# A change to a kernel

A Trainium2 kernel in Tile for eight cores. Each change is traced through the code before it is run; then its result is given, and at the end why.

## The inputs

From the reference program:

~~~python
kernel_name = 'mk_conv_preact_d2_conv_nchw64_r2_238195'
~~~

The reference program's inputs, by name, type and shape, before any split over the cores:

~~~text
x: bfloat16 [4, 32, 128, 128]
L0_conv_W_in: bfloat16 [255, 32]
L0_conv_W_dw: bfloat16 [85, 1, 3, 3]
L0_conv_fft_weight: bfloat16 [85, 1, 1, 8, 5]
L0_conv_W_out: bfloat16 [32, 85]
L1_conv_W_in: bfloat16 [255, 32]
L1_conv_W_dw: bfloat16 [85, 1, 3, 3]
L1_conv_fft_weight: bfloat16 [85, 1, 1, 8, 5]
L1_conv_W_out: bfloat16 [32, 85]
~~~

## The kernel

This version passes the check below.

~~~python
import numpy as np
import ml_dtypes
import concourse.bass as bass
import concourse.tile as tile
from contextlib import ExitStack
from concourse import mybir
from concourse.libnrt import get_dma_mask_from_physical, logical_to_physical_core_id, PhysicalAddress
BF = mybir.dt.bfloat16
F32 = mybir.dt.float32
U32 = mybir.dt.uint32
AF = mybir.ActivationFunctionType
ALU = mybir.AluOpType
HID, DIM = 85, 32
GN_EPS = 1e-5
def input_shard_spec():
    return {"x": (("core_a", "core_b"), None, "hbm", None)}
def _dft():
    rows, widx = [], []
    hh, ww = np.meshgrid(np.arange(8), np.arange(8), indexing="ij")
    for v in range(5):
        for u in range(8):
            if v in (0, 4):
                if u > 4:
                    continue
                ids = [(u, v)] if u in (0, 4) else [(u, v), (8 - u, v)]
            else:
                ids = [(u, v)]
            ph = 2 * np.pi * (u * hh + v * ww) / 8
            c, s = np.cos(ph), np.sin(ph)
            for b in ((c,) if (v in (0, 4) and u in (0, 4)) else (c, s)):
                rows.append((b / np.linalg.norm(b)).reshape(64))
                widx.append(ids)
    F = np.array(rows)
    assert F.shape == (64, 64) and np.allclose(F @ F.T, np.eye(64))
    S = np.zeros((40, 64))
    for f, ids in enumerate(widx):
        for (u, v) in ids:
            S[u * 5 + v, f] += 1.0 / len(ids)
    return F, S
def _consts():
    F, S = _dft()
    A = np.zeros((8, 2, 8, 2, 64))
    for p in range(2):
        A[:, p, :, p, :] = F.reshape(64, 8, 8).transpose(1, 2, 0)
    A = A.reshape(128, 128)
    cb = np.zeros((128, 512))
    cb[:, 0:128] = np.eye(128)
    cb[:, 128:256] = A
    cb[:, 256:384] = A.T
    cb[0:40, 384:448] = S
    cb[0:40, 448:512] = S
    k = np.arange(128)
    cf = (k[:, None] % 32 == k[None, :] % 32).astype(np.float32) / 16384.0
    return cb.astype(ml_dtypes.bfloat16), cf
def _peer(arm, r):
    me = arm.logical
    phys = logical_to_physical_core_id(me - me % 8 + r, arm.node_id_4)
    pa = PhysicalAddress.from_phys(phys, node_id=arm.node_id_4)
    return dict(pid=pa.pnc, routing_id=pa.rid, dma_engine_mask=get_dma_mask_from_physical(arm.pa.phys, phys))
def _engines(mask):
    return bin(mask).count("1")
def kernel(tc, ins, outs):
    nc = tc.nc
    cb_np, cf_np = _consts()
    cb_d = nc.inline_tensor(cb_np, name="cb")
    cf_d = nc.inline_tensor(cf_np, name="cf")
    x, out = ins["x"], outs[0]
    ET = mybir.EngineType
    GROUPS = [list(range(8))]
    with ExitStack() as es:
        pool = es.enter_context(tc.sbuf_pool(name="c", bufs=1))
        work = es.enter_context(tc.sbuf_pool(name="w", bufs=4))
        psA = es.enter_context(tc.psum_pool(name="pa", bufs=4))
        psB = es.enter_context(tc.psum_pool(name="pb", bufs=4))
        es.enter_context(tc.manual_schedule(engines={ET.PE, ET.Activation, ET.DVE, ET.Pool}))
        XB0 = pool.tile([128, 2, 1024], BF, name="XB0")
        XP = [pool.tile([128, 18, 130], BF, name=f"XP{l}") for l in range(2)]
        XS = [pool.tile([128, 2, 2, 512], BF, name=f"XS{l}") for l in range(2)]
        XH = [pool.tile([128, 2, 2, 4, 128], BF, name=f"XH{l}") for l in range(2)]
        HX = [pool.tile([128, 128], BF, name=f"HX{l}") for l in range(2)]
        st = [pool.tile([128, 2, n], F32, name=f"st{n}") for n in (2, 4)]
        sx = [pool.tile([128, 2, n], F32, name=f"sx{n}") for n in (2, 4)]
        X2 = pool.tile([128, 2048], BF, name="X2")
        obuf = [pool.tile([128, 2, 4, n], BF, name=f"obuf{i}") for i, n in enumerate((1024, 512, 256, 256))]
        cb = pool.tile([128, 512], BF, name="cbs")
        comb = pool.tile([128, 128], F32, name="cfs")
        msk = pool.tile([128, 2], F32, name="msks")
        mhalf = pool.tile([128, 1], F32, name="mhalf")
        for kr in range(2):
            nc.sync.dma_start(out=XB0[:, kr, :], in_=x[0, :, :, :].rearrange("c (j k r) w -> k j c (r w)", j=4, k=2)[kr])
        def load(l, q):
            W_in, W_dw, W_ff, W_out = (ins[f"L{l}_conv_{n}"] for n in ("W_in", "W_dw", "fft_weight", "W_out"))
            win = pool.tile([HID, 3, DIM], BF, name=f"win{l}")
            q.dma_start(out=win[:], in_=W_in[:, :].rearrange("(t o) c -> o t c", t=3))
            wdw = pool.tile([HID, 9], BF, name=f"wdw{l}")
            nc.sync.dma_start(out=wdw[:], in_=W_dw[:, :, :, :].rearrange("o u a b -> o (u a b)"))
            wff = pool.tile([HID, 40], BF, name=f"wff{l}")
            nc.sync.dma_start(out=wff[:], in_=W_ff[:, :, :, :, :].rearrange("o u t a b -> o (u t a b)"))
            wou = pool.tile([DIM, HID], BF, name=f"wou{l}")
            nc.sync.dma_start(out=wou[:], in_=W_out[:, :])
            return win, wdw, wff, wou
        nc.sync.dma_start(out=cb[:], in_=cb_d[:])
        raw0 = load(0, nc.sync)
        one = pool.tile([128, 1], F32, name="one")
        nc.vector.memset(one[:], 0.0)
        nc.scalar.activation(out=one[:], in_=one[:], func=AF.Gelu)
        nc.sync.dma_start(out=comb[:], in_=cf_d[:])
        rows_j = x[0, :, :, :].rearrange("c (j r) w -> r j c w", j=4)
        nc.sync.dma_start(out=XP[0][32:128, 0, 1:129], in_=rows_j[15, 0:3])
        nc.sync.dma_start(out=XP[0][0:96, 17, 1:129], in_=rows_j[0, 1:4])
        raw1 = load(1, nc.sync)
        for l in range(2):
            nc.gpsimd.memset(HX[l][:].bitcast(U32), 0)
        nc.gpsimd.memset(mhalf[:], -0.5)
        I, A, AT, E = cb[:, 0:128], cb[:, 128:256], cb[:, 256:384], cb[0:40, 384:512]
        def bank(a=False):
            return psA.tile([128, 512], F32, name="cv") if a else psB.tile([128, 512], F32, name="b")
        def warm(n):
            pt = bank(True)
            for _ in range(n):
                nc.tensor.matmul(pt[:], I, cb[:], start=True, stop=True)
        def repeat(l, raw):
            rep = pool.tile([HID, 3, 4, DIM], BF, name=f"rep{l}")
            (nc.vector if l else nc.gpsimd).tensor_copy(out=rep[:], in_=raw[0][:].unsqueeze(2).broadcast_to([HID, 3, 4, DIM]))
            return rep
        def diagonal(l, raw):
            dia = pool.tile([HID, 9, HID], BF, name=f"dia{l}")
            for e, t0, t1 in ((nc.gpsimd, 0, 9),) if l else ((nc.gpsimd, 0, 4), (nc.vector, 4, 9)):
                e.tensor_tensor(out=dia[:, t0:t1], in0=I[0:HID, 0:HID].unsqueeze(1).broadcast_to([HID, t1 - t0, HID]),
                                in1=raw[1][:, t0:t1].unsqueeze(2).broadcast_to([HID, t1 - t0, HID]), op=ALU.mult)
            return dia
        def evac(o, i, dve):
            if dve:
                nc.vector.tensor_copy(out=o, in_=i)
            else:
                nc.scalar.activation(out=o, in_=i, func=AF.Copy)
        def weights_a(l, raw, rep):
            _, _, wff, wou = raw
            lt = [rep[:, t].rearrange("o g c -> o (g c)") for t in range(3)]
            r = {}
            pt = bank(True)
            for t in range(2):
                nc.tensor.matmul(pt[:, HID * t:HID * t + HID], lt[1 + t], I[0:HID, 0:HID], start=True, stop=True)
            nc.tensor.matmul(pt[0:HID, 200:200 + DIM], wou[:], I[0:DIM, 0:DIM], start=True, stop=True)
            nc.tensor.matmul(pt[0:40, 240:240 + HID], wff[:], I[0:HID, 0:HID], start=True, stop=True)
            wft = pool.tile([40, HID], BF, name=f"wft{l}")
            nc.vector.tensor_copy(out=wft[:], in_=pt[0:40, 240:240 + HID])
            r["wo"] = pool.tile([HID, DIM], BF, name=f"wo{l}")
            nc.vector.tensor_copy(out=r["wo"][:], in_=pt[0:HID, 200:200 + DIM])
            r["wfg"] = pool.tile([128, 2, HID], F32, name=f"wfg{l}")
            nc.scalar.activation(out=r["wfg"][:], in_=pt[:, 0:2 * HID].rearrange("p (t o) -> p t o", t=2), func=AF.Copy)
            r["dc"] = pool.tile([HID, 1], F32, name=f"dc{l}")
            nc.vector.tensor_copy(out=r["dc"][:], in_=wff[:, 0:1])
            r["wft"] = wft
            return r
        def weights_r(l, r):
            pt = bank(l == 0)
            nc.tensor.matmul(pt[:, 0:HID], E, r["wft"][:], start=True, stop=True)
            r["wr"] = pool.tile([128, HID], F32, name=f"wr{l}")
            nc.vector.tensor_copy(out=r["wr"][:], in_=pt[:, 0:HID])
        def weights_b(l, rep, dia, r):
            r["wc"] = pool.tile([128, 9, HID], F32, name=f"wc{l}")
            for t0, n in ((0, 4), (4, 5)):
                pt = bank(l == 0)
                nc.tensor.matmul(pt[:, 0:n * HID], rep[:, 0].rearrange("o g c -> o (g c)"), dia[:, t0:t0 + n].rearrange("o t k -> o (t k)"),
                                 start=True, stop=True)
                evac(r["wc"][:, t0:t0 + n], pt[:, 0:n * HID].rearrange("p (t o) -> p t o", o=HID), l == 1)
        def exchange(l, edges):
            n = 2 + 2 * l
            with tc.collective(replica_groups=GROUPS, shared_outs=[sx[l][:], HX[l][:]], sems=2, stream=f"pair{l}") as cc:
                for arm in tc.SwitchCoreId([ET.Pool]):
                    rank = arm.logical % 8
                    t = _peer(arm, rank ^ 1)
                    e = _engines(t["dma_engine_mask"])
                    cc.remote_dma(sx[l][:], st[l][:], remote_sem=cc.sems[1], **t)
                    for src, dst in edges(rank % 2):
                        cc.remote_dma(dst, src, remote_sem=cc.sems[0], **t)
                    if l == 0:
                        nc.gpsimd.memset(msk[:, 0:1], float(rank % 2))
                        nc.gpsimd.memset(msk[:, 1:2], float(1 - rank % 2))
                    cc.wait_inc(cc.sems[1], e, acquire=[sx[l][:]])
                    cc.wait_inc(cc.sems[0], len(edges(rank % 2)) * e, acquire=[HX[l][:]])
        def own_stats(l):
            n = 2 + 2 * l
            ps = bank()
            nc.tensor.matmul(ps[:, 0:2 * n], comb[:], st[l][:].rearrange("p a n -> p (a n)"), start=True, stop=False)
            return ps
        def affine(l, w, ps, mid_pe, mid_dve):
            n = 2 + 2 * l
            nc.tensor.matmul(ps[:, 0:2 * n], comb[:], sx[l][:].rearrange("p a n -> p (a n)"), start=False, stop=True)
            mid_pe()
            m = pool.tile([128, 2], F32, name=f"mm{l}")
            nc.vector.tensor_reduce(out=m[:], in_=ps[:, 0:2 * n].rearrange("p (a n) -> p a n", a=2), axis=mybir.AxisListType.X, op=ALU.add)
            v = pool.tile([128, 2], F32, name=f"vv{l}")
            nc.vector.scalar_tensor_tensor(out=v[:, 0:1], in0=m[:, 0:1], scalar=m[:, 0:1], in1=m[:, 1:2], op0=ALU.mult, op1=ALU.subtract, reverse1=True)
            nc.vector.tensor_scalar(out=v[:, 1:2], in0=v[:, 0:1], scalar1=0.0, scalar2=GN_EPS, op0=ALU.max, op1=ALU.add)
            s = pool.tile([128, 1], F32, name=f"sc{l}")
            nc.gpsimd.tensor_tensor(out=s[:], in0=v[:, 1:2], in1=mhalf[:], op=ALU.pow)
            mhl = pool.tile([128, 2], BF, name=f"mhl{l}")
            nc.vector.tensor_scalar(out=mhl[:, 0:1], in0=m[:, 0:1], scalar1=-1.0, scalar2=None, op0=ALU.mult)
            nc.vector.scalar_tensor_tensor(out=mhl[:, 1:2], in0=m[:, 0:1], scalar=-1.0, in1=mhl[:, 0:1], op0=ALU.mult, op1=ALU.subtract)
            mid_dve()
            wg = pool.tile([128, HID], BF, name=f"wge{l}")
            nc.scalar.activation(out=wg[:], in_=w["wfg"][:, 1], func=AF.Copy, scale=s[:])
            wf = pool.tile([128, HID], BF, name=f"wfe{l}")
            nc.vector.tensor_scalar(out=wf[:], in0=w["wfg"][:, 0], scalar1=s[:], scalar2=None, op0=ALU.mult)
            wc = pool.tile([128, 9, HID], BF, name=f"wce{l}")
            nc.scalar.activation(out=wc[:, 0:4], in_=w["wc"][:, 0:4], func=AF.Copy, scale=s[:])
            nc.vector.tensor_scalar(out=wc[:, 4:9], in0=w["wc"][:, 4:9], scalar1=s[:], scalar2=None, op0=ALU.mult)
            mp = pool.tile([128, 2], F32, name=f"mp{l}")
            nc.gpsimd.tensor_tensor(out=mp[:], in0=m[:, 0:1].broadcast_to([128, 2]), in1=msk[:], op=ALU.mult)
            for i, p0, row in ((0, 0, 0), (1, 96, 17)):
                nc.gpsimd.tensor_scalar(out=XP[l][p0:p0 + 32, row, 1:129], in0=HX[l][p0:p0 + 32, :],
                                        scalar1=msk[p0:p0 + 32, i:i + 1], scalar2=mp[p0:p0 + 32, 1 - i:2 - i], op0=ALU.mult, op1=ALU.add)
            nc.gpsimd.tensor_copy(out=XP[l][:, :, 0:130:129], in_=m[:, 0:1].unsqueeze(1).broadcast_to([128, 18, 2]))
            return dict(w, wfe=wf, wge=wg, wce=wc, mhl=mhl, m=m)
        def gate_bias(l, w):
            pb = bank()
            for i in range(2):
                nc.tensor.matmul(pb[0:HID, 0:1], w["wge"][0:32, :], w["mhl"][0:32, i:i + 1], start=(i == 0), stop=(i == 1), tile_position=(0, 0))
            w["bg"] = pool.tile([HID, 1], F32, name=f"bg{l}")
            nc.vector.tensor_copy(out=w["bg"][:], in_=pb[0:HID, 0:1])
        def conv_bias(l, w):
            pb = bank(True)
            nc.tensor.matmul(pb[0:HID, 0:2], w["wfe"][0:32, :], w["mhl"][0:32, :], start=True, stop=True, tile_position=(0, 0))
            for t in range(9):
                nc.tensor.matmul(pb[0:HID, 2:4], w["wce"][0:32, t, :], w["mhl"][0:32, :], start=(t == 0), stop=(t == 8), tile_position=(0, 0))
            pc = pool.tile([HID, 2], F32, name=f"pc{l}")
            nc.vector.tensor_reduce(out=pc[:], in_=pb[0:HID, 0:4].rearrange("p (a b) -> p a b", b=2), axis=mybir.AxisListType.X, op=ALU.add)
            w["bc"] = pool.tile([HID, 1], F32, name=f"bc{l}")
            nc.vector.scalar_tensor_tensor(out=w["bc"][:], in0=pc[:, 0:1], scalar=w["dc"][:], in1=pc[:, 1:2], op0=ALU.mult, op1=ALU.add)
        xts = {}
        def trans_a(l, g, a=False):
            kr, hh = g
            p0 = bank(a)
            for s in range(4):
                nc.tensor.matmul(p0[:, 128 * s:128 * s + 128], XS[l][:, kr, hh, 128 * s:128 * s + 128], I, start=True, stop=True)
            xt = xts[l, g] = work.tile([128, 4, 128], BF, name="xt")
            evac(xt[:].rearrange("p s n -> p (s n)"), p0[:], False)
        def trans_b(l, g, a=False):
            kr, hh = g
            xt = xts[l, g]
            p1 = bank(a)
            for s in range(4):
                nc.tensor.matmul(p1[:, 128 * s:128 * s + 128], xt[:, s, :], A, start=True, stop=True)
            evac(XH[l][:, kr, hh].rearrange("p s n -> p (s n)"), p1[:], False)
        def halves(l, g):
            return l == 1 and g[0] == 1
        def gate_mix(l, w, g, ge, v2, pair):
            a, b = g
            other = [j for j in range(4) if j not in pair]
            pts = [bank() for _ in range(4)]
            for j in pair:
                P = slice(32 * j, 32 * j + 32)
                rhs = XS[l][P, a, b, :] if not halves(l, g) else XS[1][P, a].rearrange("p h (s r w) -> p r (h s) w", s=4, w=16)[:, 4 * b:4 * b + 4]
                o = pts[j][0:HID, :] if not halves(l, g) else pts[j][0:HID, :].rearrange("p (r s w) -> p r s w", r=4, w=16)
                nc.tensor.matmul(o, w["wge"][P, :], rhs, start=True, stop=True, tile_position=(32 * j, 0))
            for s in range(4):
                for j in other:
                    nc.tensor.matmul(pts[j][:, HID * s:HID * s + HID], XH[l][32 * j:32 * j + 32, a, b, s, :], w["wfe"][32 * j:32 * j + 32, :],
                                     start=True, stop=True, tile_position=(32 * j, 0))
            for j in pair:
                nc.scalar.activation(out=ge[:, j, :], in_=pts[j][0:HID, :], func=AF.Gelu, bias=w["bg"][:])
            for j in other:
                nc.vector.tensor_tensor(out=v2[:, j], in0=pts[j][:, 0:4 * HID].rearrange("p (s o) -> p s o", s=4),
                                        in1=w["wr"][:].unsqueeze(1).broadcast_to([128, 4, HID]), op=ALU.mult)
        def conv(l, w, g, cvs, taps):
            a, b = g
            for t in taps:
                dy, dx = t // 3, t % 3
                for j in range(4):
                    P = slice(32 * j, 32 * j + 32)
                    if not halves(l, g):
                        rhs = XP[l][P, 8 * a + dy:8 * a + dy + 8, 64 * b + dx:64 * b + dx + 64].rearrange("p r (s w) -> p s r w", w=16)
                        o = cvs[j][0:HID, :].rearrange("p (s r w) -> p s r w", s=4, w=16)
                    else:
                        rhs = XP[1][P, 8 * a + 4 * b + dy:8 * a + 4 * b + dy + 4, dx:dx + 128]
                        o = cvs[j][0:HID, :].rearrange("p (r w) -> p r w", w=128)
                    nc.tensor.matmul(o, w["wce"][P, t, :], rhs, start=(t == 0), stop=False, tile_position=(32 * j, 0))
        def inverse(l, w, g, cvs, v2s, ge, split=None):
            a, b = g
            fu = work.tile([HID, 4, 512], BF, name="fu")
            tm = work.tile([HID, 2, 512], BF, name="tm")
            def combine(j, c):
                if j % 2 == 0:
                    nc.vector.scalar_tensor_tensor(out=fu[:, j, c], in0=cvs[j][0:HID, c], scalar=w["bc"][:], in1=ge[:, j, c], op0=ALU.add, op1=ALU.mult)
                else:
                    nc.scalar.activation(out=tm[:, j // 2, c], in_=cvs[j][0:HID, c], func=AF.Identity, bias=w["bc"][:])
            def product(c, engines=(nc.vector, nc.vector)):
                for j, e in zip((1, 3), engines):
                    e.tensor_tensor(out=fu[:, j, c], in0=tm[:, j // 2, c], in1=ge[:, j, c], op=ALU.mult)
            for j in range(4):
                if not halves(l, g):
                    for s in range(4):
                        nc.tensor.matmul(cvs[j][0:HID, 128 * s:128 * s + 128], v2s[0][:, j, s, :], AT, start=False, stop=(s == 3))
                else:
                    o = cvs[j][0:HID, :].rearrange("p (r s w) -> p s r w", s=8, w=16)
                    for s in range(8):
                        nc.tensor.matmul(o[:, s], v2s[s // 4][:, j, s % 4, :], AT[:, 64 * b:64 * b + 64], start=False, stop=(s == 7))
                if not split:
                    combine(j, slice(0, 512))
            if not split:
                return fu, lambda: product(slice(0, 512))
            for c in split:
                for j in range(4):
                    combine(j, c)
                if c is not split[-1]:
                    product(c)
            return fu, lambda: product(split[-1])
        def wout(l, w, q, g, fu, c=slice(0, 512)):
            a, b = g
            po = bank()
            for j in range(4):
                nc.tensor.matmul(po[32 * j:32 * j + 32, c], w["wo"][:], fu[:, j, c], start=True, stop=True, tile_position=(0, 32 * j))
            if l == 0:
                nc.vector.scalar_tensor_tensor(out=XS[1][:, a, b, :], in0=po[:], scalar=1.0, in1=XS[0][:, a, b, :], op0=ALU.mult, op1=ALU.add,
                                               accum_out=st[1][:, 0, q:q + 1])
                strips = XS[1][:, a, b, :].rearrange("p (s r w) -> p r s w", s=4, w=16)
                nc.gpsimd.tensor_copy(out=XP[1][:, 1 + 8 * a:9 + 8 * a, 1 + 64 * b:65 + 64 * b].rearrange("p r (s w) -> p r s w", w=16), in_=strips)
                if a == 0:
                    nc.sync.dma_start(out=XP[1][0:96, 17, 1 + 64 * b:65 + 64 * b], in_=strips[32:128, 0])
                else:
                    nc.sync.dma_start(out=XP[1][32:128, 0, 1 + 64 * b:65 + 64 * b], in_=strips[0:96, 7])
            else:
                if halves(l, g):
                    r0, r1 = c.start // 128, c.stop // 128
                    row = 8 * a + 4 * b
                    o = X2[:, 128 * (row + r0):128 * (row + r1)].rearrange("p (r w) -> p r w", w=128)
                    i0, i1 = po[:, c].rearrange("p (r w) -> p r w", w=128), XP[1][:, 1 + row + r0:1 + row + r1, 1:129]
                else:
                    strips = lambda t: t.rearrange("p (s r w) -> p r s w", s=4, w=16)
                    o, i0, i1 = X2[:, 0:1024].rearrange("p (r s w) -> p r s w", r=8, w=16)[:, :, 4 * b:4 * b + 4], \
                        strips(po[:]), strips(XS[1][:, a, b, :])
                nc.vector.tensor_tensor(out=o, in0=i0, in1=i1, op=ALU.add)
        def square(q, g):
            jk = work.tile([128, 512], BF, name="jk")
            nc.scalar.activation(out=jk[:], in_=XS[1][:, g[0], g[1], :], func=AF.Square, accum_out=st[1][:, 1, q:q + 1])
        G = ((0, 0), (0, 1), (1, 0), (1, 1))
        def layer(l, w, jobs, before, after):
            ge, v2 = {}, {}
            def start(q, pair):
                if q not in ge:
                    ge[q] = work.tile([HID, 4, 512], BF, name="ge")
                    v2[q] = work.tile([128, 4, 4, HID], BF, name="v2")
                gate_mix(l, w, G[q], ge[q], v2[q], pair)
            first, second = (0, 1), (2, 3)
            start(0, first)
            conv_bias(l, w)
            prev = None
            stream = {0: {2: [(0, second)], 7: [(1, first)]}, 1: {1: [(1, second)], 6: [(2, first)]},
                      2: {1: [(2, second)], 5: [(3, first)]}, 3: {1: [(3, second)]}}
            if l == 1:
                stream[2][8] = stream[3].pop(1)
            for q, g in enumerate(G):
                at = dict(jobs.get(q, {}))
                for t, js in stream[q].items():
                    at[t] = [lambda j=j: start(*j) for j in js] + at.get(t, [])
                if q:
                    at[4] = at.get(4, []) + [lambda: wout(l, w, q - 1, G[q - 1], prev)] + ([lambda: square(q - 1, G[q - 1])] if l == 0 else [])
                cvs = [psA.tile([128, 512], F32, name="cv") for _ in range(4)]
                for t in range(9):
                    for f in at.get(t, []):
                        f()
                    conv(l, w, g, cvs, [t])
                for f in before[q]:
                    f()
                last = l == 1 and q == 3
                split = [slice(0, 256), slice(256, 512)] if last else None
                fu, rest = inverse(l, w, g, cvs, [v2[q]] if not halves(l, g) else [v2[2], v2[3]], ge[q], split)
                for f in after[q]:
                    f()
                if last:
                    wout(l, w, 3, g, fu, split[0])
                rest()
                prev = fu
                if last:
                    wout(l, w, 3, g, fu, split[1])
            if l == 0:
                wout(l, w, 3, G[3], prev)
                warm(3)
                square(3, G[3])
        rep0 = repeat(0, raw0)
        for kr in range(2):
            jk = work.tile([128, 1024], BF, name="jq")
            nc.scalar.activation(out=jk[:], in_=XB0[:, kr, :], func=AF.Square, accum_out=st[0][:, 1, kr:kr + 1])
            nc.vector.tensor_copy(out=XS[0][:, kr].rearrange("p h (s r w) -> p r (h s) w", s=4, w=16),
                                  in_=XB0[:, kr, :].rearrange("p (r s w) -> p r s w", s=8, w=16))
            jk = work.tile([128, 1024], BF, name="jr")
            nc.vector.tensor_scalar(out=jk[:], in0=XB0[:, kr, :], scalar1=1.0, scalar2=0.0, op0=ALU.mult, op1=ALU.add, accum_out=st[0][:, 0, kr:kr + 1])
        dia0 = diagonal(0, raw0)
        exchange(0, lambda odd: [(XB0[0:32, 0, 0:128], HX[0][96:128, :])] if odd else [(XB0[96:128, 1, 896:1024], HX[0][0:32, :])])
        warm(1)
        trans_a(0, G[0], True)
        w0 = weights_a(0, raw0, rep0)
        weights_b(0, rep0, dia0, w0)
        trans_a(0, G[1], True)
        ps0 = own_stats(0)
        trans_b(0, G[0], True)
        weights_r(0, w0)
        warm(1)
        for kr in range(2):
            nc.vector.tensor_copy(out=XP[0][:, 1 + 8 * kr:9 + 8 * kr, 1:129], in_=XB0[:, kr, :].rearrange("p (r w) -> p r w", w=128))
        rep1 = repeat(1, raw1)
        def peer0():
            trans_b(0, G[1], True)
            warm(2)
        w0 = affine(0, w0, ps0, peer0, lambda: None)
        gate_bias(0, w0)
        dia1 = diagonal(1, raw1)
        TA = lambda l, g: (lambda: trans_a(l, G[g]))
        TB = lambda l, g: (lambda: trans_b(l, G[g]))
        layer(0, w0, {}, [[TA(0, 2)], [TA(0, 3), TA(1, 0)], [TA(1, 1)], [TA(1, 2)]],
              [[TB(0, 2)], [TB(0, 3), TB(1, 0)], [TB(1, 1)], []])
        exchange(1, lambda odd: [(XP[1][0:32, 1, 1:129], HX[1][96:128, :])] if odd else [(XP[1][96:128, 16, 1:129], HX[1][0:32, :])])
        trans_a(1, G[3])
        w1 = weights_a(1, raw1, rep1)
        weights_b(1, rep1, dia1, w1)
        ps1 = own_stats(1)
        weights_r(1, w1)
        warm(3)
        w1 = affine(1, w1, ps1, lambda: warm(4), lambda: None)
        gate_bias(1, w1)
        layer(1, w1, {}, [[], [], [], []], [[TB(1, 2)], [TB(1, 3)], [], []])
        parts = ((0, 1024), (1024, 512), (1536, 256), (1792, 256))
        with tc.collective(replica_groups=GROUPS, shared_outs=[o[:] for o in obuf], sems=4, stream="gather") as cc:
            for arm in tc.SwitchCoreId([ET.Pool]):
                rank = arm.logical % 8
                if rank:
                    t = _peer(arm, 0)
                    for i, (c, n) in enumerate(parts):
                        for j in range(4):
                            cc.remote_dma(obuf[i][32 * (rank // 2):32 * (rank // 2) + 32, rank % 2, j], X2[32 * j:32 * j + 32, c:c + n],
                                          remote_sem=cc.sems[i], **t)
                else:
                    cc.wait_entry_barrier(synchronizes=[o[:] for o in obuf])
                    tot = 0
                    for r in range(1, 8):
                        src = logical_to_physical_core_id(arm.logical + r, arm.node_id_4)
                        tot += _engines(get_dma_mask_from_physical(src, arm.pa.phys))
                    for i, (c, n) in enumerate(parts):
                        dst = out[:, :, :, :].rearrange("b c (g r) w -> (b c) g (r w)", r=16)[:, :, c:c + n]
                        nc.gpsimd.dma_start(out=out[0, :, 0:64, :].rearrange("c (j r) w -> j c (r w)", j=4)[:, :, c:c + n], in_=X2[:, c:c + n])
                        cc.wait_inc(cc.sems[i], 4 * tot, acquire=[obuf[i][:]])
                        src = obuf[i][:].rearrange("p f j n -> p (f j) n")
                        nc.gpsimd.dma_start(out=dst[32:128], in_=src[32:128])
                        nc.gpsimd.dma_start(out=dst[0:32, 4:8], in_=src[0:32, 4:8])
~~~

## The check

Each version is built for the chip and then run in the instruction-level simulator with its race detector on. The run must end, and the outputs must be finite and agree with the reference within bounds. A version can fail by a data race, a semaphore race, a deadlock, NaN or inf, wrong values, a read of memory that it has not written, or a refusal by the build. The simulator fills memory that was never written with NaN and refuses most reads of bytes that still belong to an earlier tile. Tile gives a tile its slot at its first write; tiles of one tag take their slots in the order in which the code first writes them, while other ready work may be reordered; a deadlock over slots is found when the kernel is built. The race detector takes semaphore waits and drains, with what follows from them, as order. Queue order serves between TensorE's matmuls and transposes, except in the row-tile case below; on another engine it does not order a compute instruction's write after an earlier compute instruction's read, whatever the distance. It also counts as data races, when nothing orders them, two engines on one PSUM bank and 32-partition quadrant, reads included; two matmuls from different row tiles of one tiling mode into one bank and quadrant; and two Pool instructions in which different Q7 cores both read or both write the same 16 partitions, the cores being counted from each operand's start partition. A wait on an engine's compute instruction covers its earlier compute instructions. Most reads of SBUF or PSUM bytes last written under another tensor's name are refused, padding included.

## Change 1, to the kernel above

~~~diff
--- before.py
+++ after.py
@@ -39,9 +39,9 @@
     return F, S
 def _consts():
     F, S = _dft()
-    A = np.zeros((8, 2, 8, 2, 64))
+    A = np.zeros((2, 64, 2, 64))
     for p in range(2):
-        A[:, p, :, p, :] = F.reshape(64, 8, 8).transpose(1, 2, 0)
+        A[p, :, p, :] = F.T
     A = A.reshape(128, 128)
     cb = np.zeros((128, 512))
     cb[:, 0:128] = np.eye(128)
@@ -221,7 +221,7 @@
             w["bg"] = pool.tile([HID, 1], F32, name=f"bg{l}")
             nc.vector.tensor_copy(out=w["bg"][:], in_=pb[0:HID, 0:1])
         def conv_bias(l, w):
-            pb = bank(True)
+            pb = bank()
             nc.tensor.matmul(pb[0:HID, 0:2], w["wfe"][0:32, :], w["mhl"][0:32, :], start=True, stop=True, tile_position=(0, 0))
             for t in range(9):
                 nc.tensor.matmul(pb[0:HID, 2:4], w["wce"][0:32, t, :], w["mhl"][0:32, :], start=(t == 0), stop=(t == 8), tile_position=(0, 0))
@@ -252,8 +252,8 @@
             pts = [bank() for _ in range(4)]
             for j in pair:
                 P = slice(32 * j, 32 * j + 32)
-                rhs = XS[l][P, a, b, :] if not halves(l, g) else XS[1][P, a].rearrange("p h (s r w) -> p r (h s) w", s=4, w=16)[:, 4 * b:4 * b + 4]
-                o = pts[j][0:HID, :] if not halves(l, g) else pts[j][0:HID, :].rearrange("p (r s w) -> p r s w", r=4, w=16)
+                rhs = XS[l][P, a, b, :] if not halves(l, g) else XS[1][P, a].rearrange("p h (s r w) -> p r (h s) w", s=8, w=8)[:, 4 * b:4 * b + 4]
+                o = pts[j][0:HID, :] if not halves(l, g) else pts[j][0:HID, :].rearrange("p (r s w) -> p r s w", r=4, w=8)
                 nc.tensor.matmul(o, w["wge"][P, :], rhs, start=True, stop=True, tile_position=(32 * j, 0))
             for s in range(4):
                 for j in other:
@@ -271,8 +271,8 @@
                 for j in range(4):
                     P = slice(32 * j, 32 * j + 32)
                     if not halves(l, g):
-                        rhs = XP[l][P, 8 * a + dy:8 * a + dy + 8, 64 * b + dx:64 * b + dx + 64].rearrange("p r (s w) -> p s r w", w=16)
-                        o = cvs[j][0:HID, :].rearrange("p (s r w) -> p s r w", s=4, w=16)
+                        rhs = XP[l][P, 8 * a + dy:8 * a + dy + 8, 64 * b + dx:64 * b + dx + 64].rearrange("p r (s w) -> p s r w", w=8)
+                        o = cvs[j][0:HID, :].rearrange("p (s r w) -> p s r w", s=8, w=8)
                     else:
                         rhs = XP[1][P, 8 * a + 4 * b + dy:8 * a + 4 * b + dy + 4, dx:dx + 128]
                         o = cvs[j][0:HID, :].rearrange("p (r w) -> p r w", w=128)
@@ -289,16 +289,21 @@
             def product(c, engines=(nc.vector, nc.vector)):
                 for j, e in zip((1, 3), engines):
                     e.tensor_tensor(out=fu[:, j, c], in0=tm[:, j // 2, c], in1=ge[:, j, c], op=ALU.mult)
-            for j in range(4):
-                if not halves(l, g):
-                    for s in range(4):
-                        nc.tensor.matmul(cvs[j][0:HID, 128 * s:128 * s + 128], v2s[0][:, j, s, :], AT, start=False, stop=(s == 3))
-                else:
-                    o = cvs[j][0:HID, :].rearrange("p (r s w) -> p s r w", s=8, w=16)
-                    for s in range(8):
-                        nc.tensor.matmul(o[:, s], v2s[s // 4][:, j, s % 4, :], AT[:, 64 * b:64 * b + 64], start=False, stop=(s == 7))
+            hv = halves(l, g)
+            for j0 in (0, 2):
+                for ph in range(2):
+                    for s in range(8 if hv else 4):
+                        for h in range(2):
+                            j, H = j0 + (h ^ ph), slice(64 * h, 64 * h + 64)
+                            if hv:
+                                o, r = cvs[j][0:HID, :].rearrange("p (r s w) -> p s r w", s=16, w=8)[:, 2 * s + h], AT[H, 64 * h + 32 * b:64 * h + 32 * b + 32]
+                            else:
+                                o, r = cvs[j][0:HID, 128 * s + 64 * h:128 * s + 64 * h + 64], AT[H, H]
+                            nc.tensor.matmul(o, v2s[s // 4][H, j, s % 4, :], r, start=False, stop=(ph == 1 and s == (7 if hv else 3)),
+                                             tile_position=(64 * h, 0))
                 if not split:
-                    combine(j, slice(0, 512))
+                    combine(j0, slice(0, 512))
+                    combine(j0 + 1, slice(0, 512))
             if not split:
                 return fu, lambda: product(slice(0, 512))
             for c in split:
@@ -315,8 +320,8 @@
             if l == 0:
                 nc.vector.scalar_tensor_tensor(out=XS[1][:, a, b, :], in0=po[:], scalar=1.0, in1=XS[0][:, a, b, :], op0=ALU.mult, op1=ALU.add,
                                                accum_out=st[1][:, 0, q:q + 1])
-                strips = XS[1][:, a, b, :].rearrange("p (s r w) -> p r s w", s=4, w=16)
-                nc.gpsimd.tensor_copy(out=XP[1][:, 1 + 8 * a:9 + 8 * a, 1 + 64 * b:65 + 64 * b].rearrange("p r (s w) -> p r s w", w=16), in_=strips)
+                strips = XS[1][:, a, b, :].rearrange("p (s r w) -> p r s w", s=8, w=8)
+                nc.gpsimd.tensor_copy(out=XP[1][:, 1 + 8 * a:9 + 8 * a, 1 + 64 * b:65 + 64 * b].rearrange("p r (s w) -> p r s w", w=8), in_=strips)
                 if a == 0:
                     nc.sync.dma_start(out=XP[1][0:96, 17, 1 + 64 * b:65 + 64 * b], in_=strips[32:128, 0])
                 else:
@@ -328,63 +333,54 @@
                     o = X2[:, 128 * (row + r0):128 * (row + r1)].rearrange("p (r w) -> p r w", w=128)
                     i0, i1 = po[:, c].rearrange("p (r w) -> p r w", w=128), XP[1][:, 1 + row + r0:1 + row + r1, 1:129]
                 else:
-                    strips = lambda t: t.rearrange("p (s r w) -> p r s w", s=4, w=16)
-                    o, i0, i1 = X2[:, 0:1024].rearrange("p (r s w) -> p r s w", r=8, w=16)[:, :, 4 * b:4 * b + 4], \
+                    strips = lambda t: t.rearrange("p (s r w) -> p r s w", s=8, w=8)
+                    o, i0, i1 = X2[:, 0:1024].rearrange("p (r s w) -> p r s w", r=8, w=8)[:, :, 8 * b:8 * b + 8], \
                         strips(po[:]), strips(XS[1][:, a, b, :])
                 nc.vector.tensor_tensor(out=o, in0=i0, in1=i1, op=ALU.add)
         def square(q, g):
             jk = work.tile([128, 512], BF, name="jk")
             nc.scalar.activation(out=jk[:], in_=XS[1][:, g[0], g[1], :], func=AF.Square, accum_out=st[1][:, 1, q:q + 1])
         G = ((0, 0), (0, 1), (1, 0), (1, 1))
-        def layer(l, w, jobs, before, after):
-            ge, v2 = {}, {}
-            def start(q, pair):
-                if q not in ge:
-                    ge[q] = work.tile([HID, 4, 512], BF, name="ge")
-                    v2[q] = work.tile([128, 4, 4, HID], BF, name="v2")
-                gate_mix(l, w, G[q], ge[q], v2[q], pair)
-            first, second = (0, 1), (2, 3)
-            start(0, first)
-            conv_bias(l, w)
-            prev = None
-            stream = {0: {2: [(0, second)], 7: [(1, first)]}, 1: {1: [(1, second)], 6: [(2, first)]},
-                      2: {1: [(2, second)], 5: [(3, first)]}, 3: {1: [(3, second)]}}
-            if l == 1:
-                stream[2][8] = stream[3].pop(1)
-            for q, g in enumerate(G):
-                at = dict(jobs.get(q, {}))
-                for t, js in stream[q].items():
-                    at[t] = [lambda j=j: start(*j) for j in js] + at.get(t, [])
-                if q:
-                    at[4] = at.get(4, []) + [lambda: wout(l, w, q - 1, G[q - 1], prev)] + ([lambda: square(q - 1, G[q - 1])] if l == 0 else [])
-                cvs = [psA.tile([128, 512], F32, name="cv") for _ in range(4)]
-                for t in range(9):
-                    for f in at.get(t, []):
-                        f()
-                    conv(l, w, g, cvs, [t])
-                for f in before[q]:
-                    f()
-                last = l == 1 and q == 3
-                split = [slice(0, 256), slice(256, 512)] if last else None
-                fu, rest = inverse(l, w, g, cvs, [v2[q]] if not halves(l, g) else [v2[2], v2[3]], ge[q], split)
-                for f in after[q]:
-                    f()
-                if last:
-                    wout(l, w, 3, g, fu, split[0])
-                rest()
-                prev = fu
-                if last:
-                    wout(l, w, 3, g, fu, split[1])
-            if l == 0:
-                wout(l, w, 3, G[3], prev)
-                warm(3)
-                square(3, G[3])
+        def layer(l, w, plan):
+            ge, v2, fus = {}, {}, {}
+            for q, steps in enumerate(plan):
+                g = G[q]
+                cvs = None
+                for k in steps.split():
+                    n = int(k[1]) if len(k) > 1 else None
+                    if k[0] == "J":
+                        if n not in ge:
+                            ge[n] = work.tile([HID, 4, 512], BF, name="ge")
+                            v2[n] = work.tile([128, 4, 4, HID], BF, name="v2")
+                        gate_mix(l, w, G[n], ge[n], v2[n], (0, 1) if k[2] == "a" else (2, 3))
+                    elif k == "C":
+                        conv_bias(l, w)
+                    elif k == "I":
+                        split = [slice(0, 256), slice(256, 512)] if l == 1 and q == 3 else None
+                        fus[q] = inverse(l, w, g, cvs, [v2[q]] if not halves(l, g) else [v2[2], v2[3]], ge[q], split)
+                    elif k == "R":
+                        fus[q][1]()
+                    elif k[0] == "W":
+                        c = {"": slice(0, 512), "a": slice(0, 256), "b": slice(256, 512)}[k[2:]]
+                        wout(l, w, n, G[n], fus[n][0], c)
+                    elif k[0] == "S":
+                        square(n, G[n])
+                    elif k[0] == "A":
+                        trans_a(n, G[int(k[2])])
+                    elif k[0] == "B":
+                        trans_b(n, G[int(k[2])])
+                    elif k[0] == "w":
+                        warm(n)
+                    else:
+                        if k == "0":
+                            cvs = [psA.tile([128, 512], F32, name="cv") for _ in range(4)]
+                        conv(l, w, g, cvs, [int(k)])
         rep0 = repeat(0, raw0)
         for kr in range(2):
             jk = work.tile([128, 1024], BF, name="jq")
             nc.scalar.activation(out=jk[:], in_=XB0[:, kr, :], func=AF.Square, accum_out=st[0][:, 1, kr:kr + 1])
-            nc.vector.tensor_copy(out=XS[0][:, kr].rearrange("p h (s r w) -> p r (h s) w", s=4, w=16),
-                                  in_=XB0[:, kr, :].rearrange("p (r s w) -> p r s w", s=8, w=16))
+            nc.vector.tensor_copy(out=XS[0][:, kr].rearrange("p h (s r w) -> p r (h s) w", s=8, w=8),
+                                  in_=XB0[:, kr, :].rearrange("p (r s w) -> p r s w", s=16, w=8))
             jk = work.tile([128, 1024], BF, name="jr")
             nc.vector.tensor_scalar(out=jk[:], in0=XB0[:, kr, :], scalar1=1.0, scalar2=0.0, op0=ALU.mult, op1=ALU.add, accum_out=st[0][:, 0, kr:kr + 1])
         dia0 = diagonal(0, raw0)
@@ -407,10 +403,10 @@
         w0 = affine(0, w0, ps0, peer0, lambda: None)
         gate_bias(0, w0)
         dia1 = diagonal(1, raw1)
-        TA = lambda l, g: (lambda: trans_a(l, G[g]))
-        TB = lambda l, g: (lambda: trans_b(l, G[g]))
-        layer(0, w0, {}, [[TA(0, 2)], [TA(0, 3), TA(1, 0)], [TA(1, 1)], [TA(1, 2)]],
-              [[TB(0, 2)], [TB(0, 3), TB(1, 0)], [TB(1, 1)], []])
+        layer(0, w0, ["J0a 0 1 J0b 2 3 J1a 4 A02 5 6 7 J1b 8 C B02 I R A03",
+                      "0 J2a 1 2 3 4 5 J2b 6 7 8 I W0 R B03 S0",
+                      "0 J3a 1 2 3 4 5 J3b 6 7 8 A10 I W1 R B10 S1",
+                      "0 1 2 3 W2 S2 4 5 6 7 8 A11 I R B11 A12 W3 S3"])
         exchange(1, lambda odd: [(XP[1][0:32, 1, 1:129], HX[1][96:128, :])] if odd else [(XP[1][96:128, 16, 1:129], HX[1][0:32, :])])
         trans_a(1, G[3])
         w1 = weights_a(1, raw1, rep1)
@@ -420,7 +416,10 @@
         warm(3)
         w1 = affine(1, w1, ps1, lambda: warm(4), lambda: None)
         gate_bias(1, w1)
-        layer(1, w1, {}, [[], [], [], []], [[TB(1, 2)], [TB(1, 3)], [], []])
+        layer(1, w1, ["J0a 0 1 J0b 2 3 J1a 4 5 6 7 J1b 8 C B12 I R",
+                      "0 J2a 1 2 3 4 5 J2b 6 7 8 B13 I W0 R",
+                      "0 J3a 1 2 3 W1 4 5 J3b 6 7 8 I R",
+                      "0 1 2 3 W2 4 5 6 7 8 I W3a R W3b"])
         parts = ((0, 1024), (1024, 512), (1536, 256), (1792, 256))
         with tc.collective(replica_groups=GROUPS, shared_outs=[o[:] for o in obuf], sems=4, stream="gather") as cc:
             for arm in tc.SwitchCoreId([ET.Pool]):
~~~

### Trace

1. The diff, in order.
 - `_consts`: `A` becomes block diagonal over two 8x8 blocks, `[2,64,2,64]` reshaped to 128x128.
 - `conv_bias`: its bank moves from tag `cv` (psA) to `b` (psB).
 - `gate_mix`: `rhs` and `o` views for halves change to 8-wide strips.
 - `conv`: the strip view changes to `s=8, w=8`.
 - `inverse`: K=128 matmuls become K=64 matmuls at `tile_position=(64 * h, 0)` on banks `cvs[j]`; `combine` is now called in pairs.
 - `wout`: strip views change.
 - `layer`: rewritten to run a string plan.
 - `XS[0]` copy: strip view changes.
 - The two calls to `layer`: plan strings replace job lists. No semaphore or collective line is altered.

2. `A`. `F.T[k, f]` has k = 8*hh + ww. A 64-element block of `XS` under "(s r w)" with s=8, w=8 has index 8*r + w, so r meets hh and w meets ww. `trans_a` takes 128 columns, now two whole blocks, and `trans_b` multiplies by diag(F.T, F.T), giving rows ordered (p, f). `E` is S twice, the same (p, f) order, so `wr` lines up with `v2`. `cb[:, 256:384] = A.T` is diag(F, F). `AT[H, H]` is F in both blocks. The values agree.

3. `gate_mix` for halves. `XS[1][P, a]` is [32, 2, 512]; "p r (h s) w" gives [32, 8, 16, 8], and rows 4b..4b+3 give 4*16*8 = 512. `o` with r=4, w=8 has s=16, also 512. The shapes match. In `conv`, 64 columns split as s=8 by w=8, and `o` holds (s=8, r=8, w=8) = 512; these also match. In `wout` layer 1, `X2[:, 0:1024]` is r=8, s=16, w=8; strips 8b..8b+7 equal the 64 columns of half b. All are in bounds.

4. `conv_bias` in psB. Tag `b` has 4 slots and `gate_mix` takes all 4 at once. With `C` after `J1b`, the four banks of `J1b` are freed by the Gelu and multiply evacuations, which precede the bias evacuation in code order and need only `bg`, `ge` and `v2`. `bc` is made before `I` reads it. Does this close a slot cycle? No: nothing those evacuations need comes after `C`.

5. The plan parser. `J0a` gives n=0 and pair (0,1); `A02` gives layer 0, group 2; `W3a` selects columns 0:256; `0` allocates the four `cv` banks. Layer 0: `A02` and `B02` in q=0 precede `J2a` in q=1; `A03` and `B03` precede `J3a` in q=2. `A10` in q=2 follows `W0` in q=1; `A11` in q=3 follows `W1`; `A12` follows `W2`. `B10` and `B11` come before layer 1's `J0a` and `J1a`. Layer 1: `B12` precedes `J2a`, `B13` precedes `J3a`, and `J3b` precedes the `I` of q=2, which reads `v2[2]` and `v2[3]`. Each W comes after its R. `ge`, `v2`, `fu` and `xt` have 4 buffers. No read comes before its writer.

6. `inverse`, values. Non-halves: for s, h the output columns are 128s+64h to +64, the lhsT is `v2s[0][H, j, s, :]` with partitions 64h.., and rhs is `AT[H, H]`. Over ph and h each j gets both h once: j0 takes h=0 at ph=0 and h=1 at ph=1. Halves: the `o` view has s=16, and `[:, 2*s+h]` is [85, 4, 8] = 32 columns; rhs `AT[H, 64h+32b: +32]` is 32 columns, rows 4b..4b+3 of the block. The sum is complete and right.

7. `inverse`, row tiles. The order for j0=0, non-halves, by hand:
 - ph=0, s=0: h=0 (rows 0-63) into cvs[0]; h=1 (rows 64-127) into cvs[1].
 - ph=0, s=1 and s=2 repeat this; s=3: h=0 into cvs[0], then h=1 into cvs[1].
 - ph=1, s=0: j = 0 + (0^1) = 1, so h=0 into cvs[1]; then h=1 into cvs[0].
 - ph=1, s=3 ends with h=0 into cvs[1], h=1 into cvs[0].
 Within a phase the two row tiles hit different banks. Is the phase boundary ordered? The last matmul of ph=0 writes cvs[1], output partitions 0 to 84 (quadrants 0 to 2), from row tile 64; the very next one writes cvs[1], the same quadrants, from row tile 0. The columns are disjoint (448:512 against 0:64), but the rule goes by bank and quadrant.

8. Can anything order that pair? Both are 64-row tiles and write the same output partitions, 0 to 84, so the tiling mode is the same. The ph=1 matmul reads `v2s` and `AT`, and its siblings have already waited for those; no instruction of another engine stands between, because `combine` comes only after both phases. Queue order does not serve across row tiles. The Trainium skill, PSUM page, says that different row tiles must not access one bank at once, that software has to synchronise them, and that two such TensorE writes raise the collision (silently wrong sums at one or two columns). The framework gives two TensorE instructions queue order only and names this very case as not covered. The pair cvs[0], h=0 of ph=0 against h=1 of ph=1, is equally unordered. The question does not close.

9. Was this arrangement present before? The removed lines used all 128 rows for each matmul, one row tile, so no pair of row tiles met in a bank. `conv` keeps row tile 32j to cvs[j] alone, and `gate_mix` keeps j to `pts[j]`. The conv-to-inverse passage changes tiling mode (32 rows to 64), which the stated rule leaves out. The fault is therefore local to the new phase boundary, and it recurs for j0=2, for every q and in both layers.

10. Weighing. Layout, plan order, slots and values all close. The unordered writes in step 7 are issued back to back in the fixed PE order of the manual schedule, so they are met in the first `I` of layer 0 on any schedule. The forecast is a data race on a PSUM bank between two row tiles.

Verdict before the run: it fails with a data race (chance of passing: 10 in 100).

### Result

The version failed with a data race.

~~~text
concourse.bass_interp.WorkerRaceCondition: Worker process crashed during simulation: 1 (exit code 1), 2 (exit code 1), 3 (exit code 1), 4 (exit code 1), 5 (exit code 1), 6 (exit code 1), 7 (exit code 1)
Worker 1 raised bass_rust.PsumBankConflict: PSUM bank conflict (core 0): PE WRITE(cv_3363) and the earlier PE WRITE(cv_3363) both use PSUM bank 2, partitions 0-31, and nothing orders them: the earlier instruction is PE instruction #264 and engine PE is only synchronized with PE instructions through #210. PSUM collision: two Tensor Engine matmuls from different row tiles (stationary operands at SBUF partitions 64 and 0, tiling mode 64x128) write the same PSUM bank quadrant (partitions 0-84 and 0-84) without ordering. The PE array runs different row tiles of one tiling mode concurrently; on trn2 [cut]
Prior Instruction I-3495 :  PE Matmult out=[dt.float32@cv_3363_set+448:[[512, 85], [1, 64]]] in=[dt.bfloat16@cbs_126_set+33088:[[512, 64], [1, 64]], dt.bfloat16@v2_3343_set+87635:[[1360, 64], [1, 85]]] start_tensor_calc=False stop_tensor_calc=False tile_size=(64, 128) tile_position=(64, 0) ldweights=False  layer=timed_kernel
Current Instruction I-3496 :  PE Matmult out=[dt.float32@cv_3363_set:[[512, 85], [1, 64]]] in=[dt.bfloat16@cbs_126_set+256:[[512, 64], [1, 64]], dt.bfloat16@v2_3343_set+340:[[1360, 64], [1, 85]]] start_tensor_calc=False stop_tensor_calc=False tile_size=(64, 128) tile_position=(0, 0) ldweights=False  layer=timed_kernel
Prior Instruction Traceback:
File "kernel.py", line 406, in kernel
layer(0, w0, ["J0a 0 1 J0b 2 3 J1a 4 A02 5 6 7 J1b 8 C B02 I R A03",
File "kernel.py", line 360, in layer
fus[q] = inverse(l, w, g, cvs, [v2[q]] if not halves(l, g) else [v2[2], v2[3]], ge[q], split)
File "kernel.py", line 302, in inverse
nc.tensor.matmul(o, v2s[s // 4][H, j, s
~~~

## Trying a fix

Step 7, with step 8, found this: PE instruction #264 writes cv_3363 at +448 from row tile 64, the next writes it at +0 from row tile 0, and PE is synchronized only through #210. An engine can wait on PE, and PE on it, at each phase boundary.

~~~diff
--- before.py
+++ after.py
@@ -293,4 +293,7 @@
             for j0 in (0, 2):
                 for ph in range(2):
+                    if ph:
+                        sy = work.tile([HID, 2], F32, name="sy")
+                        nc.vector.tensor_copy(out=sy[:], in_=cvs[j0 + 1][0:HID, 0:512:511])
                     for s in range(8 if hv else 4):
                         for h in range(2):
~~~

Column 511 is written by the last matmul of phase 0 and column 0 by the first of phase 1, in both layouts. VectorE therefore waits for all of phase 0, and TensorE waits for VectorE; the same wait covers cvs[j0]. The scratch takes little SBUF and every wait follows code order. The risks are the simulator's treatment of a read inside an open accumulation group, and a value or plan fault that the race hid. Chance of passing: 82 in 100.

The patched version stopped with an error in the simulator.

~~~text
concourse.bass_interp.WorkerFailure: Worker process crashed during simulation: 1 (exit code 1), 2 (exit code 1), 3 (exit code 1), 4 (exit code 1), 5 (exit code 1), 6 (exit code 1), 7 (exit code 1), 8 (exit code 1)
Worker 1 raised RuntimeError: Attempt to read from psum tensor cv_3363 but that data is in the middle of an accumulation group.
(The other workers' errors are in this exception's `raised`, and on stderr.)
~~~

### A second try, on top of the first

The first try named the race rightly, but its patch fell short: the simulator stopped before the repair could be judged. `conv` opens the group of each `cvs[j]` at t == 0, and only the last matmul of ph == 1 in `inverse` has stop=True. The added copy read `cvs[j0 + 1]` between the phases, so it read cv_3363 in the middle of that group, which the message refuses. The round trip through VectorE can still serve, but over a bank with no open group. A small matmul after phase 0 writes a bank of tag `b` with start and stop, VectorE copies it out, and a second matmul overwrites it and must wait for that copy. The copy's wait covers the earlier PE instructions, and later ones in the queue follow the second matmul. This keeps both K=64 row tiles.

~~~diff
--- before.py
+++ after.py
@@ -294,6 +294,9 @@
                 for ph in range(2):
                     if ph:
-                        sy = work.tile([HID, 2], F32, name="sy")
-                        nc.vector.tensor_copy(out=sy[:], in_=cvs[j0 + 1][0:HID, 0:512:511])
+                        pt = bank()
+                        sy = work.tile([128, 2], F32, name="sy")
+                        nc.tensor.matmul(pt[:, 0:2], I, cb[:, 0:2], start=True, stop=True)
+                        nc.vector.tensor_copy(out=sy[:], in_=pt[:, 0:2])
+                        nc.tensor.matmul(pt[:, 0:2], I, cb[:, 0:2], start=True, stop=True)
                     for s in range(8 if hv else 4):
                         for h in range(2):
~~~

The copy now reads a finished group, and the overwrite makes TensorE wait for VectorE, which waited for a matmul behind all of phase 0. Each boundary takes one more slot of tag b, but every earlier user of that tag has its evacuation earlier in the code, so no slot cycle should arise. The scratch is small. What remains is a fault in the plan, the values or the tail that the earlier stops hid. Chance of passing: 83 in 100.

The patched version passed the check.

The pass confirms that a VectorE round trip through a closed bank orders the two phases while both K=64 row tiles stay; the patched version was not run on a chip. It cures the fault at both boundaries of each `inverse`. The second matmul of each `pt` is never read, so the last use of that slot is this matmul and not the copy; it too stands earlier in the code than any later user of the slot.

## Why change 1 failed

The deciding rule stands in the check text and on the Trainium skill's PSUM page: queue order does not order different row tiles of one tiling mode in one bank and quadrant. Before the change, `inverse` used one 128-row tile.

The first try showed a second rule: the simulator refuses a read of PSUM in the middle of an accumulation group. That page says that hardware allows such a read when it is synchronised.

A chip would be harmed by the failing version: the page measured error 1004 for such writes of four or more columns, and here each of the two writes has 64 (this kernel was not run).

The trace in hindsight. Step 7 decided it and names the very pair in the message; step 8 gives the rule.

Three side claims are false.
- Step 5, "Each W comes after its R": `W3a` precedes `R` in "I W3a R W3b". It is safe because `inverse` has already called `product(c)` for columns 0:256.
- Step 4, "need only `bg`, `ge` and `v2`": the multiply also reads `w["wr"]`, made earlier by `weights_r`.
- Step 2, "giving rows ordered (p, f)": in `trans_b` these are columns of `p1`; they become partitions only in `gate_mix`.

The pass of the patched version bears out steps 2 to 6 in their conclusions on values, plan order and slots.

To carry over. When matmuls use different row tiles of one tiling mode, list per PSUM bank and quadrant the writes that come from different row tiles, at phase boundaries above all, and look for an order between them that is not PE queue order.
